# A change to a kernel

A Trainium2 kernel in raw Bass. Each change is traced through the code before it is run; then its result is given, and at the end why.

## The inputs

From the reference program:

~~~python
kernel_name = 'mk_vit_tower_cls_d1_tok_img512_r4_086c2f'
~~~

The reference program's inputs, by name, type and shape:

~~~text
x: float32 [64, 2, 104, 104]
cls_tok: float32 [1, 1, 128]
L0_tok_gamma: float32 [10, 104, 104]
L0_tok_beta: float32 [10, 104, 104]
L0_tok_W: float32 [128, 10, 8, 8]
L0_tok_b: float32 [128]
L0_attn_Wq: float32 [128, 128]
L0_attn_Wk: float32 [128, 128]
L0_attn_Wv: float32 [128, 128]
L0_attn_memory0: float32 [128, 128]
L0_ffn_W: float32 [7, 160, 160]
L0_ffn_b: float32 [7, 160]
~~~

## The kernel

This version passes the check below. Parts that the changes do not touch are left out, as marked.

~~~python
from contextlib import ExitStack
import concourse.bass as bass
from concourse import mybir
F32 = mybir.dt.float32
F32R = mybir.dt.float32r
ALU = mybir.AluOpType
ACT = mybir.ActivationFunctionType
AX = mybir.AxisListType
P = 128
B = 64
E = 128
S = 104
HALF = 4
N = S // (2 * HALF)
PATCHES = N * N
SHIFTS = 5
LR = 0.01
LN_EPS = 1e-5
TOK_EPS = 1e-7
PIXELS = 2 * SHIFTS * S * S
TILES = (PATCHES + 1) // 2
PER_GROUP = 4
GROUPS = (TILES + PER_GROUP - 1) // PER_GROUP
TOKENS = 2 * PER_GROUP
COLS = TOKENS * B
EARLY = 5
EARLY_SHIFTS = 2
LEAD = 2
START = -LEAD * PER_GROUP
CONV_END = 71
ROW_SLOTS = 4
ROW = (N + N + 1) * B
RING = 2 * N
G_SLOTS = 10
VALUE_SLOTS = 6
STATE_SLOTS = 9
H_SLOTS = 4
H2_SLOTS = 3
OUT_SLOTS = 3
PRODUCTS = 3
TERM_ROWS = PRODUCTS * TOKENS * 2
STAT_CHUNKS = [(0, 28), (28, 24), (52, 12), (64, 16), (80, 12), (92, 12)]
STATS = [(0, 4, "mid", 3), (100, 4, "mid", 3), (0, 4, "edge", 2), (100, 4, "edge", 2),
         (4, 48, "edge", 3), (52, 48, "edge", 3)] + [(4 * q, 4, "mid", 5) for q in range(1, 25)]
WQ, WK, WV, MEM, IDENT, SAME, BIAS, OWN = range(8)
def tokens_of(g):
    return range(TOKENS * g, min(TOKENS * g + TOKENS, PATCHES))
def tiles_of(g):
    return range(PER_GROUP * g, min(PER_GROUP * g + PER_GROUP, TILES))
def pieces(g):
    cuts, out = [tokens_of(g)[0], tokens_of(g)[-1] + 1], []
    cuts[1:1] = [t for t in tokens_of(g)[1:] if t % RING == 0]
    for a, z in zip(cuts, cuts[1:]):
        mid = a + (z - a + 1) // 2 if z - a > 4 else z
        out += [(a, mid - a)] + ([(mid, z - mid)] if mid < z else [])
    return out
def conv_items(g):
    return [(g, s, a, n) for s in range(SHIFTS) for a, n in pieces(g)]
LATE_ITEMS = [item for g in range(EARLY - 1, GROUPS) for item in conv_items(g) if g >= EARLY or item[1] >= EARLY_SHIFTS]
LATE_COST = [n for _, _, _, n in LATE_ITEMS]
FIRST = (6, 3, 2, 1, 1, 1, 1, 1)
def late_item_step(i):
    if i < sum(FIRST):
        return START + next(k for k in range(len(FIRST)) if i < sum(FIRST[:k + 1]))
    return int(sum(LATE_COST[sum(FIRST):i]) / sum(LATE_COST[sum(FIRST):]) * CONV_END)
ITEM_STEPS = [late_item_step(i) for i in range(len(LATE_ITEMS))]
GROUP_STEP = {g: max(st for (gi, _, _, _), st in zip(LATE_ITEMS, ITEM_STEPS) if gi == g) for g in range(EARLY - 1, GROUPS)}
def last_group_of_row(r):
    return (N * r + N - 1) // TOKENS
PAIRS_FROM = TILES - 9
def read_batch(t):
    if t == TILES - 1:
        return range(t, t + 1)
    if t >= PAIRS_FROM:
        return range(t - 1, t + 1) if (t - PAIRS_FROM) % 2 else range(0)
    return range(t - PER_GROUP + 1, t + 1) if t % PER_GROUP == PER_GROUP - 1 else range(0)
BATCHES = [read_batch(t) for t in range(TILES) if len(read_batch(t))]
def batch_of(t):
    return next(b for b, tiles in enumerate(BATCHES) if t in tiles)
def add_step(t):
    if t == TILES - 1:
        return t + 1
    if t >= PAIRS_FROM:
        return t + 2
    return t + PER_GROUP if t < PAIRS_FROM - PER_GROUP else PAIRS_FROM + t % PER_GROUP // 2
SECOND_LAST = GROUPS - 2
def moments_step(g):
    return add_step(tiles_of(g)[-1]) + 1
def affine_step(g):
    return moments_step(g) + (2 if tiles_of(g)[-1] < PAIRS_FROM else 1)
def finish_step(t):
    return affine_step(t // PER_GROUP) + (1, 1, 3, 4)[t % PER_GROUP]
EARLY_ROWS = 4
FIRST_SCALES = (-7, -5, -4, -3, -2)
def scale_step(r, s):
    if r == EARLY_ROWS:
        return FIRST_SCALES[s]
    g = last_group_of_row(r - 2)
    steps = [st for (gi, si, _, _), st in zip(LATE_ITEMS, ITEM_STEPS) if gi == g and si == s]
    return 1 + max(steps)
LATE_SCALES = [(r, s, scale_step(r, s)) for r in range(EARLY_ROWS, N) for s in range(SHIFTS)]
def tower(nc, x_rows, x_windows, first_offsets, gamma, beta, weight, smalls, cls_tok, out, parked):
    with ExitStack() as ctx:
        def sb(name, shape, dtype=F32):
            return ctx.enter_context(nc.sbuf_tensor(name, shape, dtype))
        def pb(name):
            return ctx.enter_context(nc.psum_tensor(name, [P, 512], F32))
        def sem(name):
            return ctx.enter_context(nc.semaphore(name))
# ... lines 110 to 114 left out
        small = sb("small", [P, 8, E])
        scaled = sb("scaled", [P, SHIFTS, RING, B])
        g_t = sb("g_t", [P, G_SLOTS, COLS])
        g_high = sb("g_high", [P, 2, COLS], F32R)
        g_low = sb("g_low", [P, 2, COLS], F32R)
        values = sb("values", [P, VALUE_SLOTS, 2, E])
        mixed = sb("mixed", [P, VALUE_SLOTS, 2, E])
        state = sb("state", [P, STATE_SLOTS, 2, E])
        terms = sb("terms", [P, GROUPS, E], F32R)
        term_parts = sb("term_parts", [P, 2, 2, 2, E], F32R)
        own_scales = sb("own_scales", [P, COLS], F32R)
# ... lines 126 to 130 left out
        wq_c = sb("wq_c", [P, E])
# ... lines 132 to 147 left out
        ln1_stats = sb("ln1_stats", [P, TILES + 1, 6])
# ... lines 149 to 163 left out
        conv_ps = [pb("conv0"), pb("conv1")]
        turn_ps = pb("turn")
        vr_ps = pb("vr_ps")
        state_ps = pb("state_ps")
        out_ps = [pb("out0"), pb("out1")]
        terms_ps = pb("terms_ps")
        stats = out_ps[1][:, 0:6 * len(STATS)].rearrange("p (a b) -> p a b", b=3)
        weighted = out_ps[1][:, 6 * len(STATS):8 * len(STATS)]
        small_in = sem("small_in")
# ... lines 173 to 178 left out
        images_in = [sem(f"images_in{i}") for i in range(len(STAT_CHUNKS))]
        terms_parked = sem("terms_parked")
        terms_in = sem("terms_in")
        mixed_in = [sem(f"mixed_in{i}") for i in range(VALUE_SLOTS)]
        stored = [sem(f"stored{i}") for i in range(OUT_SLOTS)]
        cls_stored = sem("cls_stored")
        consts_ready = sem("consts_ready")
# ... lines 186 to 214 left out
        g_ready = sem("g_ready")
        early_terms = sem("early_terms")
# ... lines 217 to 220 left out
        h_ready = sem("h_ready")
# ... lines 222 to 224 left out
        rho_ready = sem("rho_ready")
        vr_done = sem("vr_done")
        vr_ready = sem("vr_ready")
        state_done = sem("state_done")
        state_ready = sem("state_ready")
        out_done = sem("out_done")
        h2_ready = sem("h2_ready")
# ... lines 232 to 237 left out
        second_last_ready = sem("second_last_ready")
        def tile_no(t):
            return t + 2
        def ln2_cols(g):
            return (0 if g == 0 else tiles_of(g)[0] + 1), tiles_of(g)[-1] + 2
        def wait_scaled(eng, s, a, n):
            last = (a + n - 1) // N
            if a // N == 0:
                eng.wait_ge(scaled_first, s + 1)
            if last > 0:
                eng.wait_ge(scaled_rows, SHIFTS * (last - 1) + s + 1)
        def wait_group(eng, g):
            if g < EARLY:
                eng.wait_ge(g_whole, g + 1)
            else:
                eng.wait_ge(g_ready, g + 1)
        def tile_of(buf, slots, t):
            at = (t % PER_GROUP) * E
            return buf[t // PER_GROUP % slots][:, at:at + E]
# ... lines 257 to 265 left out
        def _(sp):
            def load_row(r):
                if r >= ROW_SLOTS:
                    sp.wait_ge(scaled_rows, SHIFTS * (r - 3))
                sp.dma_start(rows[:, r % ROW_SLOTS], x_windows[:, r]).then_inc(row_in[r % ROW_SLOTS], 16)
            def load_images(i):
                row, count = STAT_CHUNKS[i]
                sp.dma_start(images[:, row:row + count], x_rows[:, row:row + count]).then_inc(images_in[i], 16)
            def mix(t):
                sp.wait_ge(vr_ready, tile_no(t))
                if t >= 0:
                    sp.dma_start(mixed[0:B, t % VALUE_SLOTS], values[0:B, t % VALUE_SLOTS]).then_inc(
                        mixed_in[t % VALUE_SLOTS], 16)
                if t + 1 < TILES:
                    after = (t + 1) % VALUE_SLOTS
                    sp.dma_start(mixed[B:P, after], values[B:P, t % VALUE_SLOTS]).then_inc(mixed_in[after], 16)
            def store(g):
                if g == SECOND_LAST:
                    sp.wait_ge(second_last_ready, 1)
                else:
                    sp.wait_ge(result_ready, g + 1 if g < SECOND_LAST else g)
                count = len(tiles_of(g))
                block_of = result[g % OUT_SLOTS].rearrange("p (k e) -> p k e", e=E)
                for half in range(2 if count > 1 else 1):
                    sp.dma_start(out[:, bass.ds(1 + TOKENS * g + half, count, 2)],
                                 block_of[half * B:half * B + B, 0:count]).then_inc(stored[g % OUT_SLOTS], 16)
            sp.dma_start(gam[:], gamma).then_inc(gamma_in, 16)
            load_row(0)
            sp.dma_start(rows[:, ROW_SLOTS - 1, N:2 * N + 1], first_offsets).then_inc(first_offsets_in, 16)
            sp.dma_start(wt[:], weight).then_inc(weight_in, 16)
            sp.dma_start(small[:], smalls).then_inc(small_in, 16)
            load_row(1)
            sp.dma_start(bet[:], beta).then_inc(beta_in, 16)
            load_images(0)
            load_images(1)
            load_row(2)
            for i in range(2, len(STAT_CHUNKS)):
                load_images(i)
            sp.wait_ge(scaled_first, SHIFTS)
            load_row(3)
            mix(-1)
            sp.wait_ge(terms_zero, 1)
            sp.wait_ge(terms_parked, 32)
            full = PATCHES // TOKENS
            for prod, part in enumerate((0, 1, 0)):
                at, src = prod * 2 * TOKENS, parked[0:full * TOKENS, :, part].rearrange("(g j) k e -> (j k) g e", j=TOKENS)
                sp.dma_start(terms[at:at + 2 * TOKENS, 0:full].bitcast(F32), src).then_inc(terms_in, 16)
                sp.dma_start(terms[at:at + 2, full].bitcast(F32), parked[full * TOKENS, :, part]).then_inc(terms_in, 16)
            load_row(4)
            next_row = 5
            for t in range(START, TILES + 2):
                while next_row < N and (next_row - 3 < EARLY_ROWS or scale_step(next_row - 3, SHIFTS - 1) < t):
                    load_row(next_row)
                    next_row += 1
                if 0 <= t + PER_GROUP < TILES:
                    mix(t + PER_GROUP)
                for g in range(GROUPS):
                    if finish_step(tiles_of(g)[-1]) + 1 == t:
                        if g == 0:
                            sp.wait_ge(result_ready, 1)
                            sp.dma_start(out[:, 0], cls_result[B:P]).then_inc(cls_stored, 16)
                        store(g)
            for g in range(GROUPS):
                if finish_step(tiles_of(g)[-1]) + 1 >= TILES + 2:
                    store(g)
            for i in range(OUT_SLOTS):
                total = sum(16 * (2 if len(tiles_of(g)) > 1 else 1) for g in range(GROUPS) if g % OUT_SLOTS == i)
                sp.wait_ge(stored[i], total)
            sp.wait_ge(cls_stored, 16)
        @block.tensor
        def _(pe):
            def conv(item):
                g, s, a, n = item
                if s == 0 and a == tokens_of(g)[0] and g >= 2:
                    pe.wait_ge(g_ready, g - 1)
                wait_scaled(pe, s, a, n)
                at, first = (a - tokens_of(g)[0]) * B, s == 0 and a == tokens_of(g)[0]
                last = pe.matmul(conv_ps[g % 2][:, at:at + n * B], wt[:, s], scaled[:, s, a % RING:a % RING + n],
                                 start=first, stop=(g < EARLY and s == SHIFTS - 1), skip_group_check=True)
                if a + n == tokens_of(g)[-1] + 1:
                    last.then_inc(conv_step, 1)
                    if s == SHIFTS - 1 and g >= EARLY:
                        cols = len(tokens_of(g)) * B
                        pe.matmul(conv_ps[g % 2][:, 0:cols], terms[:, g], own_scales[:, 0:cols], start=False, stop=True,
                                  skip_group_check=True).then_inc(group_done, 1)
            def conv_shifts(g, a, z):
                for item in conv_items(g):
                    if a <= item[1] < z:
                        conv(item)
            def late_conv(t, half):
                share = [i for i, st in enumerate(ITEM_STEPS) if st == t]
                mid = (len(share) + 1) // 2
                for i in share[:mid] if half == 0 else share[mid:]:
                    conv(LATE_ITEMS[i])
            def early(g):
                if g > 0:
                    pe.wait_ge(g_whole, g)
                pe.matmul(terms_ps[:, 0:COLS], terms[:, g], own_scales[:], start=True, stop=True).then_inc(early_terms, 1)
            def turn(g):
                wait_group(pe, g)
                if g > 0:
                    pe.wait_ge(h_ready, g)
                for i in range(len(tiles_of(g))):
                    last = pe.transpose(turn_ps[:, i * E:i * E + E], g_t[:, g % G_SLOTS, i * E:i * E + E], small[:, IDENT])
                last.then_inc(turned, 1)
            def vr(t):
                g, at = t // PER_GROUP, (t % PER_GROUP) * E
                pe.wait_ge(low_ready, g + 1)
                pe.wait_ge(vr_ready, tile_no(t) - 1)
                for i, (x, w) in enumerate(((g_low, w_high), (g_high, w_low), (g_high, w_high))):
                    last = pe.matmul(vr_ps[:, 0:2 * E], x[:, g % 2, at:at + E], w[:], start=(i == 0), stop=(i == 2))
                last.then_inc(vr_done, 1)
            def update(t):
                pe.wait_ge(state_ready, tile_no(t) - 1)
                pe.wait_ge(mixed_in[t % VALUE_SLOTS], 32 * (t // VALUE_SLOTS + 1))
                last = pe.matmul(state_ps[:, 0:E], mixed[:, t % VALUE_SLOTS, 0], mixed[:, t % VALUE_SLOTS, 1],
                                 start=False, stop=False, skip_group_check=True)
                if t < TILES - 1:
                    last = pe.matmul(state_ps[:, E:2 * E], values[:, t % VALUE_SLOTS, 0], values[:, t % VALUE_SLOTS, 1],
                                     start=False, stop=False, skip_group_check=True)
                last.then_inc(state_done, 1)
            def read(t):
                pe.wait_ge(state_ready, tile_no(t))
                b, at = batch_of(t), (t % PER_GROUP) * E
                if t == BATCHES[b][0] and b > 0:
                    pe.wait_ge(h2_ready, tile_no(BATCHES[b - 2][-1] if b > 1 else -1))
                for half in range(2 if t < TILES - 1 else 1):
                    a = half * B
                    last = pe.matmul(out_ps[b % 2][a:a + B, at:at + E],
                                     g_t[:, t // PER_GROUP % G_SLOTS, at + a:at + a + B], state[:, t % STATE_SLOTS, half],
                                     start=True, stop=True, skip_group_check=True)
                if t == BATCHES[b][-1]:
                    last.then_inc(out_done, len(BATCHES[b]))
            def step(t):
                g, i = t // PER_GROUP, t % PER_GROUP
                if t >= 0:
                    update(t)
                if t == START:
                    late_conv(t, 0)
                if i == 0 and g + LEAD < GROUPS:
                    turn(g + LEAD)
                if t > START:
                    late_conv(t, 0)
                if 0 <= t + PER_GROUP < TILES:
                    vr(t + PER_GROUP)
                if i == 1 and g + LEAD + 1 < EARLY:
                    early(g + LEAD + 1)
                late_conv(t, 1)
                if t >= 0:
                    for k in read_batch(t):
                        read(k)
            pe.wait_ge(weight_in, 16)
            conv_shifts(0, 0, SHIFTS)
            pe.wait_ge(small_in, 16)
            pe.wait_ge(centered, 3)
            pe.matmul(out_ps[0][:, 0:E], wk_c[:], wq_c[:], start=True, stop=True, skip_group_check=True)
            pe.matmul(out_ps[0][:, E:2 * E], center[:], small[:, WV], start=True, stop=True,
                      skip_group_check=True).then_inc(products_done, 1)
            pe.matmul(state_ps[:, 0:E], wq_c[:], small[:, MEM], start=True, stop=False, skip_group_check=True)
            pe.matmul(state_ps[:, E:2 * E], wq_c[:], small[:, MEM], start=False, stop=False, skip_group_check=True)
            pe.wait_ge(gamma_in, 16)
            pe.wait_ge(beta_in, 16)
            pe.wait_ge(ones_ready, 1)
            for blk, ps in enumerate((turn_ps, terms_ps)):
                count = P if blk == 0 else PATCHES - P
                for kind, table in enumerate((bet, gam)):
                    for s in range(SHIFTS):
# ... lines 433 to 435 left out
                    if kind == 0:
                        pe.matmul(ps[0:count, 0:E], ones[:, 0:count], small[:, BIAS], start=False, stop=False,
                                  skip_group_check=True)
                last.then_inc(tables_done, 1)
            pe.wait_ge(cls_t_ready, 1)
            pe.wait_ge(w_vr_ready, 2)
            pe.matmul(vr_ps[:, 0:2 * E], cls_t[:], w_vr[:], start=True, stop=True).then_inc(vr_done, 1)
            conv_shifts(1, 0, SHIFTS)
            pe.wait_ge(vr_ready, 1)
            pe.matmul(state_ps[:, E:2 * E], values[:, VALUE_SLOTS - 1, 0], values[:, VALUE_SLOTS - 1, 1], start=False,
                      stop=False, skip_group_check=True).then_inc(state_done, 1)
            conv_shifts(2, 0, SHIFTS)
            conv_shifts(3, 0, 3)
            pe.wait_ge(sums_ready, 2)
            pe.matmul(out_ps[0][:, 2 * E:2 * E + 2], small[:, SAME], sums[:], start=True,
                      stop=True).then_inc(image_sums_done, 1)
            conv_shifts(3, 3, SHIFTS)
            pe.wait_ge(scale_cols_ready, 1)
            pe.matmul(out_ps[0][:, 0:B], scale_cols[:], small[:, IDENT, 0:B], start=True,
                      stop=True).then_inc(scale_rows_done, 1)
            pe.wait_ge(state_ready, 1)
            pe.matmul(out_ps[1][:, 0:E], cls_t[:], state[:, STATE_SLOTS - 1, 1], start=True,
                      stop=True).then_inc(out_done, 1)
            conv_shifts(EARLY - 1, 0, EARLY_SHIFTS)
            pe.wait_ge(own_scales_ready, 1)
            pe.wait_ge(terms_in, 16 * 2 * PRODUCTS)
            pe.wait_ge(table_low_ready, 2)
            early(0)
            for t in range(START, TILES):
                step(t)
        @block.scalar
        def _(act):
            def group_out(g):
                cols = len(tokens_of(g)) * B
                if g < EARLY:
                    act.wait_ge(conv_step, SHIFTS * (g + 1))
                else:
                    act.wait_ge(group_done, g - EARLY + 1)
                if g >= G_SLOTS:
                    act.wait_ge(out_done, tile_no(tiles_of(g - G_SLOTS)[-1]))
                act.copy(g_t[:, g % G_SLOTS, 0:cols], conv_ps[g % 2][:, 0:cols]).then_inc(g_ready, 1)
            def high(g):
                wait_group(act, g)
                if g >= 2:
                    act.wait_ge(vr_done, tile_no(tiles_of(g - 2)[-1]))
                cols = len(tiles_of(g)) * E
                act.copy(g_high[:, g % 2, 0:cols], g_t[:, g % G_SLOTS, 0:cols]).then_inc(high_ready, 1)
            def rows_out(g):
                act.wait_ge(turned, g + 1)
                if g >= H_SLOTS:
                    act.wait_ge(h2_ready, tile_no(tiles_of(g - H_SLOTS)[-1]))
                cols = len(tiles_of(g)) * E
                act.activation(h[g % H_SLOTS][:, 0:cols], turn_ps[:, 0:cols], ACT.Identity,
                               scale=moments[:, 4:5]).then_inc(h_ready, 1)
            def values_out(t):
                act.wait_ge(vr_done, tile_no(t))
                act.wait_ge(rho_ready, t // PER_GROUP + 2)
                act.activation(values[:, t % VALUE_SLOTS].rearrange("p a e -> p (a e)"), vr_ps[:, 0:2 * E], ACT.Identity,
                               scale=rho[:, t + 1:t + 2]).then_inc(vr_ready, 1)
            def state_out(t):
                act.wait_ge(state_done, tile_no(t))
                act.copy(state[:, t % STATE_SLOTS].rearrange("p a e -> p (a e)"),
                         state_ps[:, 0:2 * E]).then_inc(state_ready, 1)
            def finish(t):
                g = t // PER_GROUP
                act.wait_ge(ln2_affine_ready, g + 1)
                if t == tiles_of(g)[0] and g >= OUT_SLOTS:
                    act.wait_ge(stored[g % OUT_SLOTS], 32 * (g // OUT_SLOTS))
                last = act.activation(tile_of(result, OUT_SLOTS, t), tile_of(h2, H2_SLOTS, t), ACT.Identity,
                                      scale=ln2_gain[:, t + 1:t + 2], bias=ln2_shift[:, t + 1:t + 2])
                if t == tiles_of(g)[-1]:
                    last.then_inc(result_ready, 1)
            def finish_cls():
                act.wait_ge(ln2_affine_ready, 1)
                act.activation(cls_result[:], cls_h2[:], ACT.Identity, scale=ln2_gain[:, 0:1], bias=ln2_shift[:, 0:1])
            def step(t):
                g, i = t // PER_GROUP, t % PER_GROUP
                if t >= 0:
                    state_out(t)
                if i == 0 and g + LEAD < GROUPS:
                    high(g + LEAD)
                if t < 0 and i == 0:
                    rows_out(g + LEAD)
                if 0 <= t + PER_GROUP < TILES:
                    values_out(t + PER_GROUP)
                if t >= 0 and i == 0 and g + LEAD < GROUPS:
                    rows_out(g + LEAD)
                if t == finish_step(0):
                    finish_cls()
                for k in range(TILES):
                    if finish_step(k) == t and k // PER_GROUP != SECOND_LAST:
                        finish(k)
                for done, st in GROUP_STEP.items():
                    if st == t:
                        group_out(done)
            act.dma_start(cls_col[:], cls_tok.rearrange("(e o) -> e o", o=1)).then_inc(cls_in, 16)
            act.dma_start(cls_h[B:P], cls_tok.partition_broadcast(B)).then_inc(cls_in, 16)
            act.wait_ge(zeros_ready, 1)
            act.copy(terms[:], zeros[:].unsqueeze(1).to_broadcast([P, GROUPS, E])).then_inc(terms_zero, 1)
            act.wait_ge(scale_cols_zero, 1)
            group_out(0)
            act.wait_ge(products_done, 1)
            act.copy(w_vr[:, 0:E], out_ps[0][:, 0:E]).then_inc(w_vr_ready, 1)
            act.mul(w_vr[:, E:2 * E], out_ps[0][:, E:2 * E], LR).then_inc(w_vr_ready, 1)
            act.wait_ge(w_vr_ready, 2)
            act.copy(w_high[:], w_vr[:]).then_inc(w_high_ready, 1)
            for blk, ps in enumerate((turn_ps, terms_ps)):
                count = P if blk == 0 else PATCHES - P
                act.wait_ge(tables_done, blk + 1)
                act.copy(term_parts[0:count, blk, :, 0],
                         ps[0:count, 0:2 * E].rearrange("p (k e) -> p k e", e=E)).then_inc(table_high_ready, 1)
            act.wait_ge(vr_done, 1)
            act.wait_ge(rho_ready, 1)
            act.activation(values[:, VALUE_SLOTS - 1].rearrange("p a e -> p (a e)"), vr_ps[:, 0:2 * E], ACT.Identity,
                           scale=rho[:, 0:1]).then_inc(vr_ready, 1)
            for blk in range(2):
                count = P if blk == 0 else PATCHES - P
                act.wait_ge(table_low_ready, blk + 1)
                act.dma_start(parked[blk * P:blk * P + count], term_parts[0:count, blk].bitcast(F32)).then_inc(terms_parked, 16)
            group_out(1)
            act.wait_ge(state_done, 1)
            act.copy(state[:, STATE_SLOTS - 1, 1], state_ps[:, E:2 * E]).then_inc(state_ready, 1)
            group_out(2)
            act.wait_ge(image_power_ready, 1)
            act.copy(scale_cols[:, 0:TERM_ROWS].rearrange("p (r k) -> p r k", k=2),
# ... lines 561 to 568 left out
        def _(dve):
            def whole(g):
                dve.wait_ge(early_terms, g + 1)
                dve.wait_ge(g_ready, g + 1)
                dve.tensor_tensor(g_t[:, g % G_SLOTS], terms_ps[:, 0:COLS], g_t[:, g % G_SLOTS],
                                  ALU.add).then_inc(g_whole, 1)
            def ln1_stats_of(g, tiles, last=False):
                dve.wait_ge(h_ready, g + 1)
                for t in tiles:
                    op = dve.bn_stats(ln1_stats[:, t + 1], tile_of(h, H_SLOTS, t))
                if last:
                    op.then_inc(ln1_stats_ready, 1)
            def ln1_moments(g):
                dve.wait_ge(ln1_stats_ready, g + 2)
                for t in tiles_of(g):
                    last = dve.bn_aggr(ln1_mv[:, t + 1], ln1_stats[:, t + 1])
                last.then_inc(ln1_mv_ready, 1)
            def ln1_variance(g):
                a, z = tiles_of(g)[0] + 1, tiles_of(g)[-1] + 2
                dve.wait_ge(ln1_mv_ready, g + 2)
                dve.tensor_scalar(ln1_var[:, a:z], ln1_mv[:, a:z, 1], powers[:, 7:8], moments[:, 3:4], ALU.add,
                                  ALU.mult).then_inc(ln1_var_ready, 1)
            def add_out(t):
                g, at, a = t // PER_GROUP, (t % PER_GROUP) * E, P if t < TILES - 1 else B
                bank = out_ps[batch_of(t) % 2]
                dve.wait_ge(out_done, tile_no(BATCHES[batch_of(t)][-1]))
                if t % PER_GROUP == 0 and g >= H2_SLOTS:
                    dve.wait_ge(result_ready, g - H2_SLOTS + 1)
                dve.scalar_tensor_tensor(tile_of(h2, H2_SLOTS, t)[0:a], bank[0:a, at:at + E], rho[0:a, t + 1:t + 2],
                                         tile_of(h, H_SLOTS, t)[0:a], ALU.mult, ALU.add).then_inc(h2_ready, 1)
            def ln2_stats_of(t):
                dve.wait_ge(h2_ready, tile_no(t))
                dve.bn_stats(ln2_stats[:, t + 1], tile_of(h2, H2_SLOTS, t)).then_inc(ln2_stats_ready, 1)
            def add_cls():
                dve.wait_ge(out_done, 1)
                dve.scalar_tensor_tensor(cls_h2[B:P], out_ps[1][B:P, 0:E], rho[B:P, 0:1], cls_h[B:P], ALU.mult,
                                         ALU.add).then_inc(h2_ready, 1)
            def cls_stats():
                dve.wait_ge(h2_ready, 1)
                dve.bn_stats(ln2_stats[:, 0], cls_h2[:]).then_inc(ln2_stats_ready, 1)
            def ln2_moments(g):
                a, z = ln2_cols(g)
                dve.wait_ge(ln2_stats_ready, z)
                for c in range(a, z):
                    last = dve.bn_aggr(ln2_mv[:, c], ln2_stats[:, c])
                last.then_inc(ln2_mv_ready, 1)
            def ln2_variance(g):
                a, z = ln2_cols(g)
                dve.wait_ge(ln2_mv_ready, g + 1)
                dve.tensor_scalar(ln2_var[:, a:z], ln2_mv[:, a:z, 1], LN_EPS, None, ALU.add).then_inc(ln2_var_ready, 1)
            def ln2_affine(g):
                a, z = ln2_cols(g)
                dve.wait_ge(ln2_rstd_ready, g + 1)
                dve.tensor_scalar(ln2_gain[:, a:z], ln2_rstd[:, a:z], 1.0, None, ALU.add)
                dve.scalar_tensor_tensor(ln2_shift[:, a:z], ln2_mv[:, a:z, 0], -1.0, ln2_rstd[:, a:z], ALU.mult,
                                         ALU.mult).then_inc(ln2_affine_ready, 1)
            def step(t):
                g, i = t // PER_GROUP, t % PER_GROUP
                ahead = g + LEAD
                if i == 2 and ahead < GROUPS and len(tiles_of(ahead)) > 1:
                    ln1_stats_of(ahead, tiles_of(ahead)[3:], last=True)
                if t == -3:
                    add_cls()
                if t == -2:
                    cls_stats()
                for k in range(TILES):
                    if add_step(k) == t - 1:
                        ln2_stats_of(k)
                for k in range(TILES):
                    if add_step(k) == t:
                        add_out(k)
                if i == 1 and ahead < GROUPS:
                    ln1_stats_of(ahead, tiles_of(ahead)[:3], last=len(tiles_of(ahead)) == 1)
                for k in range(GROUPS):
                    if moments_step(k) == t:
                        ln2_moments(k)
                        ln2_variance(k)
                if i == 2 and ahead < GROUPS:
                    ln1_moments(ahead)
                    ln1_variance(ahead)
                if i == 2 and ahead + 1 < EARLY:
                    whole(ahead + 1)
                for k in range(GROUPS):
                    if affine_step(k) == t:
                        ln2_affine(k)
# ... lines 654 to 678 left out
            dve.tensor_copy(cls_t[:, B:P], cls_col[:].to_broadcast([P, B])).then_inc(cls_t_ready, 1)
            dve.bn_stats(ln1_stats[:, 0], cls_h[:]).then_inc(ln1_stats_ready, 1)
            dve.wait_ge(ln1_stats_ready, 1)
            dve.bn_aggr(ln1_mv[:, 0], ln1_stats[:, 0]).then_inc(ln1_mv_ready, 1)
            dve.wait_ge(ln1_mv_ready, 1)
            dve.tensor_scalar(ln1_var[:, 0:1], ln1_mv[:, 0, 1:2], LN_EPS, None, ALU.add).then_inc(ln1_var_ready, 1)
            for i, (row, count) in enumerate(STAT_CHUNKS):
                dve.wait_ge(images_in[i], 16)
# ... lines 687 to 695 left out
                    dve.wait_ge(w_high_ready, 1)
                    dve.tensor_tensor(w_low[:], w_vr[:], w_high[:], ALU.subtract).then_inc(w_low_ready, 1)
                if i == 1:
                    for blk, ps in enumerate((turn_ps, terms_ps)):
                        m = P if blk == 0 else PATCHES - P
                        dve.wait_ge(table_high_ready, blk + 1)
                        dve.tensor_tensor(term_parts[0:m, blk, :, 1], ps[0:m, 0:2 * E].rearrange("p (k e) -> p k e", e=E),
                                          term_parts[0:m, blk, :, 0], ALU.subtract).then_inc(table_low_ready, 1)
            last_stats.then_inc(stats_step, 1)
            dve.wait_ge(stats_step, 1)
# ... lines 706 to 708 left out
            dve.wait_ge(stats_step, 2)
            dve.tensor_reduce(sums[:, 0:1], stat_tmp[:, 0], AX.X, ALU.add).then_inc(sums_ready, 1)
            dve.tensor_tensor(stat_tmp[:, 1], stats[:, :, 1], stat_tmp[:, 0], ALU.mult).then_inc(stats_step, 1)
            dve.wait_ge(stats_step, 3)
            dve.tensor_tensor(stat_tmp[:, 0], weighted, stat_tmp[:, 1], ALU.add).then_inc(stats_step, 1)
            dve.wait_ge(stats_step, 4)
            dve.tensor_reduce(sums[:, 1:2], stat_tmp[:, 0], AX.X, ALU.add).then_inc(sums_ready, 1)
            both = out_ps[0][:, 2 * E:2 * E + 2]
            dve.wait_ge(image_sums_done, 1)
# ... lines 718 to 746 left out
        def _(pool):
            def scale(r, s):
                if s == 0:
                    pool.wait_ge(row_in[r % ROW_SLOTS], 16 * (r // ROW_SLOTS + 1))
                if r >= 2:
                    pool.wait_ge(conv_step, SHIFTS * last_group_of_row(r - 2) + s + 1)
                scale_shift(pool, r, s).then_inc(scaled_rows, 1)
            def low(g):
                pool.wait_ge(high_ready, g + 1)
                cols = len(tiles_of(g)) * E
                pool.tensor_tensor(g_low[:, g % 2, 0:cols], g_t[:, g % G_SLOTS, 0:cols], g_high[:, g % 2, 0:cols],
                                   ALU.subtract).then_inc(low_ready, 1)
            def ln1_power(g):
                a, z = tiles_of(g)[0] + 1, tiles_of(g)[-1] + 2
                pool.wait_ge(ln1_var_ready, g + 2)
                pool.tensor_tensor(rho[:, a:z], ln1_var[:, a:z], powers[:, 0:z - a], ALU.pow).then_inc(rho_ready, 1)
            def ln2_power(g):
                a, z = ln2_cols(g)
                pool.wait_ge(ln2_var_ready, g + 1)
                pool.tensor_tensor(ln2_rstd[:, a:z], ln2_var[:, a:z], powers[:, 0:z - a],
                                   ALU.pow).then_inc(ln2_rstd_ready, 1)
            def step(t):
                g, i = t // PER_GROUP, t % PER_GROUP
                if i == 0 and g + LEAD < GROUPS:
                    low(g + LEAD)
                for k in range(GROUPS):
                    if affine_step(k) - 1 == t:
                        ln2_power(k)
                if i == 3 and g + LEAD < GROUPS:
                    ln1_power(g + LEAD)
                for r, s, st in LATE_SCALES:
                    if st == t:
                        scale(r, s)
            pool.memset(powers[:, 0:6], -0.5)
            pool.memset(powers[:, 6:7], 0.5).then_inc(consts_ready, 1)
            for a, z in ((0, 2), (2, 4), (4, 6), (6, len(STATS))):
                _, n_rows, cols, w = STATS[a]
                count = n_rows * (S - 2 * HALF if cols == "mid" else 2 * HALF)
                pool.memset(stat_w[:, 0, 2 * a:2 * z], float(w * count // 2))
                last = pool.memset(stat_w[:, 1, 2 * a:2 * z], float(w))
            last.then_inc(consts_ready, 1)
            pool.wait_ge(consts_ready, 2)
            pool.wait_ge(ln1_var_ready, 1)
            pool.tensor_tensor(rho[:, 0:1], ln1_var[:, 0:1], powers[:, 0:1], ALU.pow).then_inc(rho_ready, 1)
            pool.wait_ge(gamma_in, 16)
            for r in range(1, EARLY_ROWS):
                for s in range(SHIFTS):
                    if r == EARLY_ROWS - 1 and s == 2:
                        pool.wait_ge(image_var_ready, 1)
                        pool.tensor_tensor(moments[:, 4:6], moments[:, 3:4].to_broadcast([P, 2]), powers[:, 5:7],
                                           ALU.pow).then_inc(image_power_ready, 1)
                    scale(r, s)
            for t in range(START, affine_step(GROUPS - 1)):
                step(t)
def kernel(x, cls_tok, L0_tok_gamma, L0_tok_beta, L0_tok_W, L0_tok_b, L0_attn_Wq, L0_attn_Wk, L0_attn_Wv,
# ... lines 802 to 805 left out
    def windows(a):
        m = a.shape[0]
        a = a.reshape(m, 2, N, 2, HALF, N, 2, HALF)
        return a.transpose(3, 6, 1, 4, 7, 0, 2, 5).reshape(P, m, N, N)
# ... lines 810 to 822 left out
    smalls[0:TERM_ROWS, OWN, 0:TOKENS] = np.tile(np.repeat(np.eye(TOKENS), 2, axis=0), (PRODUCTS, 1))
# ... lines 824 to 835 left out
    for name, a in arrays.items():
        in_map[name] = np.ascontiguousarray(a)
        args.append(nc.dram_tensor(name, in_map[name].shape, F32, kind="ExternalInput").ap())
    args.append(nc.dram_tensor("out", (B, PATCHES + 1, E), F32, kind="ExternalOutput").ap())
    args.append(nc.dram_tensor("parked", (PATCHES, 2, 2, E), F32, kind="Internal").ap())
# ... lines 841 to 843 left out
~~~

## The check

Each version is built for the chip and then run in the instruction-level simulator with its race detector on. The run must end, and the outputs must be finite and agree with the reference within bounds. A version can fail by a data race, a semaphore race, a deadlock, NaN or inf, wrong values, a read of memory that it has not written, or a refusal by the build. The simulator fills memory that was never written with NaN and refuses most reads of bytes that still belong to an earlier tile.

## Change 1, to the kernel above

~~~diff
--- before.py
+++ after.py
@@ -32,8 +32,8 @@
 ROW = (N + N + 1) * B
 RING = 2 * N
 G_SLOTS = 10
-VALUE_SLOTS = 6
-STATE_SLOTS = 9
+VALUE_SLOTS = 8
+STATE_SLOTS = 8
 H_SLOTS = 4
 H2_SLOTS = 3
 OUT_SLOTS = 3
@@ -67,29 +67,35 @@
 GROUP_STEP = {g: max(st for (gi, _, _, _), st in zip(LATE_ITEMS, ITEM_STEPS) if gi == g) for g in range(EARLY - 1, GROUPS)}
 def last_group_of_row(r):
     return (N * r + N - 1) // TOKENS
-PAIRS_FROM = TILES - 9
+LAST = TILES - TILES % PER_GROUP - PER_GROUP
+PAIRS = [range(t, min(t + 2, TILES)) for t in range(LAST, TILES, 2)]
+def product_batch(t):
+    if t >= LAST - 1:
+        return PAIRS[t - LAST + 1] if t - LAST + 1 < len(PAIRS) else range(0)
+    return range(t, t + PER_GROUP) if t >= 0 and t % PER_GROUP == 0 else range(0)
 def read_batch(t):
-    if t == TILES - 1:
-        return range(t, t + 1)
-    if t >= PAIRS_FROM:
-        return range(t - 1, t + 1) if (t - PAIRS_FROM) % 2 else range(0)
-    return range(t - PER_GROUP + 1, t + 1) if t % PER_GROUP == PER_GROUP - 1 else range(0)
-BATCHES = [read_batch(t) for t in range(TILES) if len(read_batch(t))]
+    if t >= LAST:
+        return PAIRS[t - LAST] if t - LAST < len(PAIRS) else range(0)
+    if t == LAST - 1:
+        return range(LAST - PER_GROUP, LAST)
+    return range(t - PER_GROUP, t) if t > 0 and t % PER_GROUP == 0 else range(0)
+END = LAST + len(PAIRS)
+BATCHES = [read_batch(t) for t in range(END) if len(read_batch(t))]
 def batch_of(t):
     return next(b for b, tiles in enumerate(BATCHES) if t in tiles)
+def sum_step(t):
+    return t - t % PER_GROUP + 1 + t % PER_GROUP // 2 if t < LAST else LAST + (t - LAST) // 2
 def add_step(t):
-    if t == TILES - 1:
-        return t + 1
-    if t >= PAIRS_FROM:
-        return t + 2
-    return t + PER_GROUP if t < PAIRS_FROM - PER_GROUP else PAIRS_FROM + t % PER_GROUP // 2
+    if t >= LAST:
+        return LAST + 1 + (t - LAST) // 2
+    return t - t % PER_GROUP + 2 * PER_GROUP - 1 if t < LAST - PER_GROUP else LAST
 SECOND_LAST = GROUPS - 2
 def moments_step(g):
     return add_step(tiles_of(g)[-1]) + 1
 def affine_step(g):
-    return moments_step(g) + (2 if tiles_of(g)[-1] < PAIRS_FROM else 1)
+    return moments_step(g) + (2 if tiles_of(g)[-1] < LAST - PER_GROUP else 1)
 def finish_step(t):
-    return affine_step(t // PER_GROUP) + (1, 1, 3, 4)[t % PER_GROUP]
+    return affine_step(t // PER_GROUP) + 1 + t % PER_GROUP
 EARLY_ROWS = 4
 FIRST_SCALES = (-7, -5, -4, -3, -2)
 def scale_step(r, s):
@@ -118,7 +124,6 @@
         g_high = sb("g_high", [P, 2, COLS], F32R)
         g_low = sb("g_low", [P, 2, COLS], F32R)
         values = sb("values", [P, VALUE_SLOTS, 2, E])
-        mixed = sb("mixed", [P, VALUE_SLOTS, 2, E])
         state = sb("state", [P, STATE_SLOTS, 2, E])
         terms = sb("terms", [P, GROUPS, E], F32R)
         term_parts = sb("term_parts", [P, 2, 2, 2, E], F32R)
@@ -164,9 +169,9 @@
         conv_ps = [pb("conv0"), pb("conv1")]
         turn_ps = pb("turn")
         vr_ps = pb("vr_ps")
-        state_ps = pb("state_ps")
+        first_ps = pb("first_ps")
         out_ps = [pb("out0"), pb("out1")]
-        terms_ps = pb("terms_ps")
+        second_ps = pb("second_ps")
         stats = out_ps[1][:, 0:6 * len(STATS)].rearrange("p (a b) -> p a b", b=3)
         weighted = out_ps[1][:, 6 * len(STATS):8 * len(STATS)]
         small_in = sem("small_in")
@@ -179,7 +184,6 @@
         images_in = [sem(f"images_in{i}") for i in range(len(STAT_CHUNKS))]
         terms_parked = sem("terms_parked")
         terms_in = sem("terms_in")
-        mixed_in = [sem(f"mixed_in{i}") for i in range(VALUE_SLOTS)]
         stored = [sem(f"stored{i}") for i in range(OUT_SLOTS)]
         cls_stored = sem("cls_stored")
         consts_ready = sem("consts_ready")
@@ -225,7 +229,9 @@
         rho_ready = sem("rho_ready")
         vr_done = sem("vr_done")
         vr_ready = sem("vr_ready")
-        state_done = sem("state_done")
+        cls_state_done = sem("cls_state_done")
+        first_done = sem("first_done")
+        second_done = sem("second_done")
         state_ready = sem("state_ready")
         out_done = sem("out_done")
         h2_ready = sem("h2_ready")
@@ -238,6 +244,8 @@
         second_last_ready = sem("second_last_ready")
         def tile_no(t):
             return t + 2
+        def states_to(t):
+            return 1 + 2 * (t + 1)
         def ln2_cols(g):
             return (0 if g == 0 else tiles_of(g)[0] + 1), tiles_of(g)[-1] + 2
         def wait_scaled(eng, s, a, n):
@@ -271,14 +279,6 @@
             def load_images(i):
                 row, count = STAT_CHUNKS[i]
                 sp.dma_start(images[:, row:row + count], x_rows[:, row:row + count]).then_inc(images_in[i], 16)
-            def mix(t):
-                sp.wait_ge(vr_ready, tile_no(t))
-                if t >= 0:
-                    sp.dma_start(mixed[0:B, t % VALUE_SLOTS], values[0:B, t % VALUE_SLOTS]).then_inc(
-                        mixed_in[t % VALUE_SLOTS], 16)
-                if t + 1 < TILES:
-                    after = (t + 1) % VALUE_SLOTS
-                    sp.dma_start(mixed[B:P, after], values[B:P, t % VALUE_SLOTS]).then_inc(mixed_in[after], 16)
             def store(g):
                 if g == SECOND_LAST:
                     sp.wait_ge(second_last_ready, 1)
@@ -303,7 +303,6 @@
                 load_images(i)
             sp.wait_ge(scaled_first, SHIFTS)
             load_row(3)
-            mix(-1)
             sp.wait_ge(terms_zero, 1)
             sp.wait_ge(terms_parked, 32)
             full = PATCHES // TOKENS
@@ -317,8 +316,6 @@
                 while next_row < N and (next_row - 3 < EARLY_ROWS or scale_step(next_row - 3, SHIFTS - 1) < t):
                     load_row(next_row)
                     next_row += 1
-                if 0 <= t + PER_GROUP < TILES:
-                    mix(t + PER_GROUP)
                 for g in range(GROUPS):
                     if finish_step(tiles_of(g)[-1]) + 1 == t:
                         if g == 0:
@@ -360,7 +357,8 @@
             def early(g):
                 if g > 0:
                     pe.wait_ge(g_whole, g)
-                pe.matmul(terms_ps[:, 0:COLS], terms[:, g], own_scales[:], start=True, stop=True).then_inc(early_terms, 1)
+                    pe.wait_ge(h_ready, g)
+                pe.matmul(turn_ps[:, 0:COLS], terms[:, g], own_scales[:], start=True, stop=True).then_inc(early_terms, 1)
             def turn(g):
                 wait_group(pe, g)
                 if g > 0:
@@ -375,17 +373,22 @@
                 for i, (x, w) in enumerate(((g_low, w_high), (g_high, w_low), (g_high, w_high))):
                     last = pe.matmul(vr_ps[:, 0:2 * E], x[:, g % 2, at:at + E], w[:], start=(i == 0), stop=(i == 2))
                 last.then_inc(vr_done, 1)
-            def update(t):
-                pe.wait_ge(state_ready, tile_no(t) - 1)
-                pe.wait_ge(mixed_in[t % VALUE_SLOTS], 32 * (t // VALUE_SLOTS + 1))
-                last = pe.matmul(state_ps[:, 0:E], mixed[:, t % VALUE_SLOTS, 0], mixed[:, t % VALUE_SLOTS, 1],
-                                 start=False, stop=False, skip_group_check=True)
-                if t < TILES - 1:
-                    last = pe.matmul(state_ps[:, E:2 * E], values[:, t % VALUE_SLOTS, 0], values[:, t % VALUE_SLOTS, 1],
-                                     start=False, stop=False, skip_group_check=True)
-                last.then_inc(state_done, 1)
+            def products(tiles):
+                pe.wait_ge(vr_ready, tile_no(tiles[-1]))
+                if tiles[-1] >= PER_GROUP:
+                    pe.wait_ge(state_ready, states_to(tiles[-1] - PER_GROUP))
+                for t in tiles:
+                    at, slot = (t % PER_GROUP) * E, t % VALUE_SLOTS
+                    first = pe.matmul(first_ps[:, at:at + E], values[0:B, slot, 0], values[0:B, slot, 1], start=True,
+                                      stop=True, skip_group_check=True)
+                    if t < TILES - 1:
+                        second = pe.matmul(second_ps[:, at:at + E], values[B:P, slot, 0], values[B:P, slot, 1], start=True,
+                                           stop=True, skip_group_check=True)
+                first.then_inc(first_done, len(tiles))
+                if tiles[-1] < TILES - 1:
+                    second.then_inc(second_done, len(tiles))
             def read(t):
-                pe.wait_ge(state_ready, tile_no(t))
+                pe.wait_ge(state_ready, min(states_to(t), states_to(TILES - 1) - 1))
                 b, at = batch_of(t), (t % PER_GROUP) * E
                 if t == BATCHES[b][0] and b > 0:
                     pe.wait_ge(h2_ready, tile_no(BATCHES[b - 2][-1] if b > 1 else -1))
@@ -398,8 +401,6 @@
                     last.then_inc(out_done, len(BATCHES[b]))
             def step(t):
                 g, i = t // PER_GROUP, t % PER_GROUP
-                if t >= 0:
-                    update(t)
                 if t == START:
                     late_conv(t, 0)
                 if i == 0 and g + LEAD < GROUPS:
@@ -411,9 +412,10 @@
                 if i == 1 and g + LEAD + 1 < EARLY:
                     early(g + LEAD + 1)
                 late_conv(t, 1)
-                if t >= 0:
-                    for k in read_batch(t):
-                        read(k)
+                if len(product_batch(t)):
+                    products(product_batch(t))
+                for k in read_batch(t):
+                    read(k)
             pe.wait_ge(weight_in, 16)
             conv_shifts(0, 0, SHIFTS)
             pe.wait_ge(small_in, 16)
@@ -421,12 +423,11 @@
             pe.matmul(out_ps[0][:, 0:E], wk_c[:], wq_c[:], start=True, stop=True, skip_group_check=True)
             pe.matmul(out_ps[0][:, E:2 * E], center[:], small[:, WV], start=True, stop=True,
                       skip_group_check=True).then_inc(products_done, 1)
-            pe.matmul(state_ps[:, 0:E], wq_c[:], small[:, MEM], start=True, stop=False, skip_group_check=True)
-            pe.matmul(state_ps[:, E:2 * E], wq_c[:], small[:, MEM], start=False, stop=False, skip_group_check=True)
+            pe.matmul(first_ps[:, 0:E], wq_c[:], small[:, MEM], start=True, stop=False, skip_group_check=True)
             pe.wait_ge(gamma_in, 16)
             pe.wait_ge(beta_in, 16)
             pe.wait_ge(ones_ready, 1)
-            for blk, ps in enumerate((turn_ps, terms_ps)):
+            for blk, ps in enumerate((turn_ps, second_ps)):
                 count = P if blk == 0 else PATCHES - P
                 for kind, table in enumerate((bet, gam)):
                     for s in range(SHIFTS):
@@ -442,8 +443,8 @@
             pe.matmul(vr_ps[:, 0:2 * E], cls_t[:], w_vr[:], start=True, stop=True).then_inc(vr_done, 1)
             conv_shifts(1, 0, SHIFTS)
             pe.wait_ge(vr_ready, 1)
-            pe.matmul(state_ps[:, E:2 * E], values[:, VALUE_SLOTS - 1, 0], values[:, VALUE_SLOTS - 1, 1], start=False,
-                      stop=False, skip_group_check=True).then_inc(state_done, 1)
+            pe.matmul(first_ps[:, 0:E], values[:, VALUE_SLOTS - 1, 0], values[:, VALUE_SLOTS - 1, 1], start=False,
+                      stop=True, skip_group_check=True).then_inc(cls_state_done, 1)
             conv_shifts(2, 0, SHIFTS)
             conv_shifts(3, 0, 3)
             pe.wait_ge(sums_ready, 2)
@@ -461,7 +462,7 @@
             pe.wait_ge(terms_in, 16 * 2 * PRODUCTS)
             pe.wait_ge(table_low_ready, 2)
             early(0)
-            for t in range(START, TILES):
+            for t in range(START, END):
                 step(t)
         @block.scalar
         def _(act):
@@ -492,10 +493,6 @@
                 act.wait_ge(rho_ready, t // PER_GROUP + 2)
                 act.activation(values[:, t % VALUE_SLOTS].rearrange("p a e -> p (a e)"), vr_ps[:, 0:2 * E], ACT.Identity,
                                scale=rho[:, t + 1:t + 2]).then_inc(vr_ready, 1)
-            def state_out(t):
-                act.wait_ge(state_done, tile_no(t))
-                act.copy(state[:, t % STATE_SLOTS].rearrange("p a e -> p (a e)"),
-                         state_ps[:, 0:2 * E]).then_inc(state_ready, 1)
             def finish(t):
                 g = t // PER_GROUP
                 act.wait_ge(ln2_affine_ready, g + 1)
@@ -510,8 +507,6 @@
                 act.activation(cls_result[:], cls_h2[:], ACT.Identity, scale=ln2_gain[:, 0:1], bias=ln2_shift[:, 0:1])
             def step(t):
                 g, i = t // PER_GROUP, t % PER_GROUP
-                if t >= 0:
-                    state_out(t)
                 if i == 0 and g + LEAD < GROUPS:
                     high(g + LEAD)
                 if t < 0 and i == 0:
@@ -539,7 +534,7 @@
             act.mul(w_vr[:, E:2 * E], out_ps[0][:, E:2 * E], LR).then_inc(w_vr_ready, 1)
             act.wait_ge(w_vr_ready, 2)
             act.copy(w_high[:], w_vr[:]).then_inc(w_high_ready, 1)
-            for blk, ps in enumerate((turn_ps, terms_ps)):
+            for blk, ps in enumerate((turn_ps, second_ps)):
                 count = P if blk == 0 else PATCHES - P
                 act.wait_ge(tables_done, blk + 1)
                 act.copy(term_parts[0:count, blk, :, 0],
@@ -553,8 +548,8 @@
                 act.wait_ge(table_low_ready, blk + 1)
                 act.dma_start(parked[blk * P:blk * P + count], term_parts[0:count, blk].bitcast(F32)).then_inc(terms_parked, 16)
             group_out(1)
-            act.wait_ge(state_done, 1)
-            act.copy(state[:, STATE_SLOTS - 1, 1], state_ps[:, E:2 * E]).then_inc(state_ready, 1)
+            act.wait_ge(cls_state_done, 1)
+            act.copy(state[:, STATE_SLOTS - 1, 1], first_ps[:, 0:E]).then_inc(state_ready, 1)
             group_out(2)
             act.wait_ge(image_power_ready, 1)
             act.copy(scale_cols[:, 0:TERM_ROWS].rearrange("p (r k) -> p r k", k=2),
@@ -570,14 +565,28 @@
             def whole(g):
                 dve.wait_ge(early_terms, g + 1)
                 dve.wait_ge(g_ready, g + 1)
-                dve.tensor_tensor(g_t[:, g % G_SLOTS], terms_ps[:, 0:COLS], g_t[:, g % G_SLOTS],
+                dve.tensor_tensor(g_t[:, g % G_SLOTS], turn_ps[:, 0:COLS], g_t[:, g % G_SLOTS],
                                   ALU.add).then_inc(g_whole, 1)
-            def ln1_stats_of(g, tiles, last=False):
+            def ln1_stats_of(t):
+                g = t // PER_GROUP
                 dve.wait_ge(h_ready, g + 1)
-                for t in tiles:
-                    op = dve.bn_stats(ln1_stats[:, t + 1], tile_of(h, H_SLOTS, t))
-                if last:
+                op = dve.bn_stats(ln1_stats[:, t + 1], tile_of(h, H_SLOTS, t))
+                if t == tiles_of(g)[-1]:
                     op.then_inc(ln1_stats_ready, 1)
+            def first_state(t):
+                dve.wait_ge(first_done, t + 1)
+                if t >= STATE_SLOTS:
+                    dve.wait_ge(out_done, tile_no(t - STATE_SLOTS))
+                dve.wait_ge(state_ready, states_to(t - 1))
+                at = (t % PER_GROUP) * E
+                dve.tensor_tensor(state[:, t % STATE_SLOTS, 0], first_ps[:, at:at + E], state[:, (t - 1) % STATE_SLOTS, 1],
+                                  ALU.add).then_inc(state_ready, 1)
+            def second_state(t):
+                dve.wait_ge(second_done, t + 1)
+                dve.wait_ge(state_ready, states_to(t) - 1)
+                at = (t % PER_GROUP) * E
+                dve.tensor_tensor(state[:, t % STATE_SLOTS, 1], second_ps[:, at:at + E], state[:, t % STATE_SLOTS, 0],
+                                  ALU.add).then_inc(state_ready, 1)
             def ln1_moments(g):
                 dve.wait_ge(ln1_stats_ready, g + 2)
                 for t in tiles_of(g):
@@ -625,8 +634,18 @@
             def step(t):
                 g, i = t // PER_GROUP, t % PER_GROUP
                 ahead = g + LEAD
-                if i == 2 and ahead < GROUPS and len(tiles_of(ahead)) > 1:
-                    ln1_stats_of(ahead, tiles_of(ahead)[3:], last=True)
+                fresh = [] if ahead >= GROUPS else list(tiles_of(ahead)[0:3] if i == 1 else tiles_of(ahead)[3:] if i == 2 else [])
+                for k in range(TILES):
+                    if sum_step(k) == t:
+                        first_state(k)
+                        if fresh:
+                            ln1_stats_of(fresh.pop(0))
+                        if k < TILES - 1:
+                            second_state(k)
+                        if fresh:
+                            ln1_stats_of(fresh.pop(0))
+                for k in fresh:
+                    ln1_stats_of(k)
                 if t == -3:
                     add_cls()
                 if t == -2:
@@ -637,8 +656,6 @@
                 for k in range(TILES):
                     if add_step(k) == t:
                         add_out(k)
-                if i == 1 and ahead < GROUPS:
-                    ln1_stats_of(ahead, tiles_of(ahead)[:3], last=len(tiles_of(ahead)) == 1)
                 for k in range(GROUPS):
                     if moments_step(k) == t:
                         ln2_moments(k)
@@ -696,7 +713,7 @@
                     dve.wait_ge(w_high_ready, 1)
                     dve.tensor_tensor(w_low[:], w_vr[:], w_high[:], ALU.subtract).then_inc(w_low_ready, 1)
                 if i == 1:
-                    for blk, ps in enumerate((turn_ps, terms_ps)):
+                    for blk, ps in enumerate((turn_ps, second_ps)):
                         m = P if blk == 0 else PATCHES - P
                         dve.wait_ge(table_high_ready, blk + 1)
                         dve.tensor_tensor(term_parts[0:m, blk, :, 1], ps[0:m, 0:2 * E].rearrange("p (k e) -> p k e", e=E),
~~~

### Trace

1. The diff, in order.
 - Constants: VALUE_SLOTS 6→8, STATE_SLOTS 9→8.
 - Schedule: `LAST`, `PAIRS`, `product_batch`, `read_batch`, `END`, `sum_step`, `add_step`, `affine_step`, `finish_step`.
 - Buffers: `mixed` goes. The banks `state_ps` and `terms_ps` become `first_ps` and `second_ps`.
 - Semaphores: `mixed_in` and `state_done` go. `cls_state_done`, `first_done` and `second_done` come, and `state_ready` is counted by `states_to`.
 - SP: `mix` goes.
 - PE: `early` moves to `turn_ps`, `products` replaces `update`, `read` has a new wait, and the class-token state goes to `first_ps[:, 0:E]`.
 - ACT: `state_out` goes, and the class-token state is copied from `first_ps`.
 - DVE: `first_state` and `second_state` are added, and the ln1 statistics are interleaved with them.

2. Constants. N=13, PATCHES=169, TILES=85, GROUPS=22, LAST=80. PAIRS are 80-81, 82-83 and 84, and END=83. Products: steps 0,4,...,76 take four tiles each, then 79, 80 and 81 take the pairs. Reads: steps 4,...,76 take the four tiles before, 79 takes 76-79, and 80, 81 and 82 take the pairs. Every tile occurs once in each. Space: `values` grows by 2048 bytes per partition, `mixed` frees 6144 and `state` frees 1024, so the total shrinks.

3. Is the arithmetic the same? Before, half 0 of tile t held the memory, all earlier tokens and token 2t; half 1 added token 2t+1. Now `state[t,0]` is the first product plus `state[t-1,1]`, and `state[t,1]` adds the second product. The class token's state is in slot 7 half 1, and (0-1)%8=7 reads it. The values match.

4. Operands. `values[0:B]` and `values[B:P]` contract over 64 partitions starting at 0 and 64, the same for both operands. The two row tiles write different banks, so the row-tile hazard in one bank does not arise. Each DVE sum has one PSUM and one SBUF input, which is legal.

5. Can `values` be overwritten early? `values_out(8)` waits for `vr_done` of `vr(8)`, issued in PE step 4. `products(0..3)` was issued in step 0, and the Trainium skill's TensorE page says matmuls complete in program order. For slot 7, `vr(7)` follows the class-token matmul. Closed by `act.wait_ge(vr_done, tile_no(t))`.

6. State counts. The class token gives 1, tiles 0-83 give 168 and tile 84 gives 1, so 170 in total. `read(84)` waits for min(171,170)=170. `first_state(8)` waits `out_done` ≥ tile_no(0)=2, reached only when batch 0-3 brings it to 5. `second_state(7)` overwrites the class-token state after `second_done` ≥ 8, whose matmuls follow the prologue read on PE. `first_state(0)` waits for `state_ready` ≥ 1, so ACT's increment comes before all of DVE's.

7. First use of the banks. `products(0..3)` has no state wait. ACT reads `first_ps` for the class token, but `pe.wait_ge(state_ready, 1)` stands in the prologue before it. The table reads of `second_ps` and `turn_ps` end with `table_low_ready`, waited at 2 before `early(0)`.

8. Does `early` collide in `turn_ps`? `early(1)` at step -7 waits `g_whole` 1 and `h_ready` 1; `rows_out(0)` is ACT step -8. `turn(1)` waits `g_whole` 2, so `whole(1)` has finished reading. `early(4)` at step 5 waits `h_ready` 4, given in ACT step 4. No overlap and no cycle.

9. Deadlock in the middle. DVE step 1 waits for PE step 0. `products(4..7)` at PE step 4 waits states_to(3)=9, given in DVE step 2. Reads 0-3 are PE step 4 and their `add_out` is DVE step 7. `rows_out(4)` at ACT step 8 needs `h2_ready` 5, given in DVE step 7. Every wait points backwards.

10. Deadlock at the end. Group 18: add 79, moments 80, affine 82, finish 83-86. Group 19: add 80, affine 82. Group 20: adds 81 and 82, affine 84. Group 21: add 83, affine 85, finish 86. `add_out(84)` waits `result_ready` 19, given by `finish(75)`, before `finish(84)`. `finish(84)` waits `stored[0]` ≥ 224, which needs `store(18)`, first in SP's final loop. The pool range ends at 84, which holds `ln2_power(21)`. No cycle. The left-out loop bounds are not judged.

11. `first_ps` and `second_ps` between groups. `products(76..79)` waits states_to(75)=153, so all four sums of the previous group have left both banks. This pattern holds for all four-tile batches.

12. The same question for the pairs. PE step 79 runs `products(80,81)` under `pe.wait_ge(state_ready, states_to(tiles[-1] - PER_GROUP))`, that is states_to(77)=157. It writes columns 0-255 of both banks. DVE's `first_state(78)`, `second_state(78)`, `first_state(79)` and `second_state(79)` read columns 256-511 of those same banks, and finish only at count 161. The bytes differ but the bank and all four quadrants are the same. The Trainium skill's PSUM page says a TensorE write and a VectorE read in one bank and quadrant at once collide even at disjoint columns.

13. Does another wait order them? The read of 76-79, which waits for 161, comes after the products in step 79. `vr(83)` before them waits for `values_out(82)` in ACT step 78. ACT up to there has waited at most for group 16's affine, DVE step 74; group 17's finish starts at 79. `rho_ready` for group 20 comes from pool step 75, after DVE step 74. `turn(21)` waits for `h_ready` 21, which needs only h2 from earlier groups. Convolutions ended by step 71. Nothing reaches DVE step 78's second half, so PE may write as soon as 157 is reached, exactly when DVE goes on to tile 78.

14. The next pairs repeat it. `products(82,83)` waits states_to(79)=161 while DVE may be reading tiles 80 and 81. `products(84)` waits states_to(80)=163 while `first_state(81)` and the later sums may read `first_ps`. By contrast `read` alternates `out_ps` and waits for whole batches, so it keeps bank order.

15. Weighing. Sums, slots, counts and the step order hold, and no cycle is found. The fault met first is the unordered PE write beside DVE reads in one PSUM bank from step 79 on. If the detector compares only bytes, the disjoint columns would let the version through; that is the doubt. Forecast: a PSUM bank conflict reported as a data race.

Verdict before the run: it passes the check (chance of passing: 42 in 100).

### Result

The version failed with a data race.

~~~text
PsumBankConflict: PSUM bank conflict (core 0): PE WRITE(first_ps) and the earlier DVE READ(first_ps) both use PSUM bank 4, partitions 0-31, and nothing orders them: the earlier instruction is DVE instruction #694 and engine PE is only synchronized with DVE instructions through #691.
Prior Instruction I-3882 : DVE TensorTensor wait:S[state_ready]>=159 out=[dt.float32@state_set+1792:[[2048, 128], [1, 128]]] in=[dt.float32@first_ps_set+384:[[512, 128], [1, 128]], dt.float32@state_set+1664:[[2048, 128], [1, 128]]] op=AluOpType.add  update:S[state_ready]++1
Current Instruction I-1722 :  PE Matmult wait:S[state_ready]>=157 out=[dt.float32@first_ps_set:[[512, 128], [1, 128]]] in=[dt.float32@values_set+128:[[2048, 64], [1, 128]], dt.float32@values_set:[[2048, 64], [1, 128]]] start_tensor_calc=True stop_tensor_calc=True tile_size=(64, 128) tile_position=(0, 0) 
~~~

## Trying a fix

Steps 12 and 13 found this fault. The PE wait for 157 is states_to(77) in `products(range(80, 82))`; the DVE read at `first_ps_set+384`, waiting for 159, is `first_state(79)`. The wait must cover every earlier tile's sums; step 14's later pairs need the same cure.

~~~diff
--- before.py
+++ after.py
@@ -376,6 +376,6 @@
             def products(tiles):
                 pe.wait_ge(vr_ready, tile_no(tiles[-1]))
-                if tiles[-1] >= PER_GROUP:
-                    pe.wait_ge(state_ready, states_to(tiles[-1] - PER_GROUP))
+                if tiles[0] > 0:
+                    pe.wait_ge(state_ready, states_to(tiles[0] - 1))
                 for t in tiles:
                     at, slot = (t % PER_GROUP) * E, t % VALUE_SLOTS
~~~

Four-tile batches keep their counts. The tail now waits for 161, 165 and 169, so both banks are drained before PE writes them. Those sums stand in DVE steps 78, 80 and 81 and need products from PE steps 76, 79 and 80, all issued earlier, so no cycle appears. No space changes. The remaining risk is a second fault in the tail or in left-out loop bounds and the second-last group's finish. Chance of passing: 80 in 100.

The patched version passed the check.

The run confirms that waiting for the sums of all earlier tiles clears the check; the patched version was not run on a chip. The patch cures the fault and gives up the overlap of a tail pair's products with the preceding sums. "The wait must cover every earlier tile's sums" is too wide for tile 84: it writes `first_ps` only, so 168 would do there, not 169. The middle pair, 82-83, could instead be written into the idle `conv_ps` banks and summed from there, but the pair 80-81 would still have to wait for 161.

## Why change 1 failed

The deciding rule is in the Trainium skill's PSUM page: a TensorE write and a VectorE read in one bank and quadrant must be ordered, disjoint columns included. On a chip an overlap gives error 1004 and mostly wrong read data.

Before the change `update(t)` waited for `state_ready` at `tile_no(t) - 1`, so ACT's copy of the previous tile had left `state_ps` before PE wrote it again.

The trace in hindsight. The forecast of step 15, a PSUM bank conflict reported as a data race, was right. The verdict line, "it passes the check", was wrong; it contradicts that forecast and its own chance of 42 in 100, which was also set too high. The weak place is step 15, "If the detector compares only bytes, the disjoint columns would let the version through". That was left as a doubt although step 12 had already cited the bank and quadrant rule, and the run shows that the detector applies it.

Step 13 says that ACT "has waited at most for group 16's affine, DVE step 74", which is false: `rows_out(21)` in ACT step 76 waits for `h2_ready` 73, given by `add_out(71)` in DVE step 75. That is still before DVE step 78, so its conclusion holds.

Step 14's further pairs, 82-83 and 84, were not shown by a run of their own, since the message names only the first; the patched version orders them too. Step 14 is wrong to name `first_state(81)` for tile 84: PE runs `read(81)` in step 80, which waits for 165, before `products(84)` in step 81. Only `first_state(82)` and `first_state(83)` were left unordered against that write. Step 10 reaches the right end.

To carry over. When batches that share a PSUM bank are made smaller than the bank, check that every pending VectorE or ScalarE access to that bank, in the quadrants being written, is ordered before the TensorE write, not just the last read of the columns being rewritten.
